# A change to a kernel

A Trainium2 kernel in raw Bass. Each change is traced through the code before it is run; then its result is given, and at the end why.

## The inputs

The reference program's inputs, by name, type and shape:

~~~text
x: float32 [8, 512, 256]
ctx_1024: float32 [8, 64, 256]
mask_BxSxS2_ff1: float32 [8, 512, 64]
L0_xattn_WQ: float32 [256, 256]
L0_xattn_bQ: float32 [256]
L0_xattn_WK: float32 [256, 256]
L0_xattn_bK: float32 [256]
L0_xattn_WV: float32 [256, 256]
L0_xattn_bV: float32 [256]
L0_xattn_Wp: float32 [256, 256]
L0_xattn_bp: float32 [256]
L0_ffn_W1: float32 [256, 1024]
L0_ffn_b1: float32 [1024]
L0_ffn_W2: float32 [1024, 256]
L0_ffn_b2: float32 [256]
L0_ffn_ln_gamma: float32 [256]
L0_ffn_ln_beta: float32 [256]
L0_ffn_Wr: float32 [256, 8]
L0_ffn_br: float32 [8]
~~~

## The kernel

This version passes the check below. Parts that the changes do not touch are left out, as marked.

~~~python
from contextlib import ExitStack
import concourse.bass as bass
from concourse import mybir
ALU = mybir.AluOpType
ACT = mybir.ActivationFunctionType
AX = mybir.AxisListType
F32 = mybir.dt.float32
F32R = mybir.dt.float32r
BF16 = mybir.dt.bfloat16
U16 = mybir.dt.uint16
U32 = mybir.dt.uint32
P = 128
# ... lines 13 to 19 left out
        self.handle, self.per = handle, per
    def at(self, batch, count=None):
        return (batch + 1) * self.per + (self.per if count is None else count)
def build_program(nc, x, ctx_in, mask, WQ, bQ, WK, bK, WV, bV, Wp, bp,
                  W1, b1, W2, b2, gamma, beta, Wr, br, out):
    B, S, D = x.shape
    CT = ctx_in.shape[1]
    F = W1.shape[1]
    E = Wr.shape[1]
    H = 16
    DK = D // H
    NT = S // P
    DC = D // P
    FC = F // P
    HH = H // 2
    R = S // H
    C = S // R
    CC = C // NT
    G = H // 2
    VW = 2 * DK + 2
    KC = B * CT // P
    QG = 4
    HP = P // 2
    assert (P, DC, R * C, HH * DK, 2 * CT, HH * CT) == (128, 2, S, P, P, 512)
# ... lines 44 to 51 left out
    def sb(name, shape, dt=F32):
        return ctx.enter_context(nc.sbuf_tensor(name, shape, dt))
# ... lines 54 to 57 left out
    def sem(name):
        return ctx.enter_context(nc.semaphore(name))
    signals = []
    key_of = [[0, 0, 1, 1], [0, 2, 1, 3]]
    ps_s, ps_l, ps_y, ps_m = (ctx.enter_context(nc.psum_tensor(f"ps_{n}", [P, 2, 512], F32)) for n in "slym")
    q_scr = nc.dram_tensor("q_scr", [2, B, H, DK, C, R], F32, kind="Internal").ap()
    v_scr = nc.dram_tensor("v_scr", [B, CT, D], F32, kind="Internal").ap()
    k_scr = nc.dram_tensor("k_scr", [B, CT, D], F32, kind="Internal").ap()
    kh_scr = nc.dram_tensor("kh_scr", [B, HP, 2 * QG * CT], F32, kind="Internal").ap()
    xt_scr = nc.dram_tensor("xt_scr", [B, P, DC * S], F32, kind="Internal").ap()
    acc_scr = nc.dram_tensor("acc_scr", [B, P, NT * (D + 1)], F32, kind="Internal").ap()
    def view(region, start, *shape):
        n = 1
        for d in shape:
            n *= d
        ap = region[:, start:start + n]
        if len(shape) == 1:
            return ap
        names = "abc"[:len(shape)]
        return ap.rearrange("p (" + " ".join(names) + ") -> p " + " ".join(names), **dict(zip(names[1:], shape[1:])))
    region_a = sb("region_a", [P, 6 * H * CT])
# ... lines 79 to 85 stand in the diff
    pT = view(region_a, 4 * H * CT, 2, G * P)
    wraw = view(region_b, 0, 2, WN)
    x2T = view(region_b, 0, DC, S)
    g = view(region_b, DC * S, 4, S)
    keep = view(region_b, DC * S + 4 * S, NT, D)
    cT = [view(r, 0, DC, B * CT) for r in region_c]
    kT = [view(r, DC * B * CT, DC, B * CT) for r in region_c]
    gs = [view(r, 0, 4, S) for r in region_c]
    wkv = [view(r, 0, 2, DC, D) for r in region_d]
    oT = [view(r, 0, DC, S) for r in region_d]
    ident = sb("ident", [P, P])
    ones = sb("ones", [P, P])
# ... lines 98 to 100 left out
    wqp = [sb(f"wqp_{n}", [P, 2, DC, D], F32R) for n in ("hi", "lo")]
# ... lines 102 to 104 left out
    w1s = [sb(f"w1_{n}", [P, DC * F], F32R) for n in ("hi", "lo")]
    w2s = [sb(f"w2_{n}", [P, FC * D], F32R) for n in ("hi", "lo")]
# ... lines 107 to 135 left out
    xa = sb("xa", [P, NT, D])
    x2 = sb("x2", [P, NT, D])
    mk = sb("mk", [P, NT, CT])
# ... lines 139 to 148 left out
    xh = [xa, sb("xh1", [P, NT, D])]
    xhT = [sb(f"xhT_{n}", [P, DC, S], F32R) for n in ("hi", "lo")]
    qn = [sb(f"qn_{n}", [P, DC, S], F32R) for n in ("hi", "lo")]
    qs = sb("qs", [P, QG, S], F32R)
    kbd = sb("kbd", [P, 2, QG, H // QG, CT], F32R)
    vbd = sb("vbd", [P, G, VW])
    w1p = [qs[:].rearrange("p m s -> p (m s)"), kbd[:].rearrange("p n m h k -> p (n m h k)")]
    w2p = [[t[:].rearrange("p c s -> p (c s)") for t in pair] for pair in (xhT, qn)]
    mx = sb("mx", [P, NT, H])
    rs = sb("rs", [P, 2, H])
    on = sb("on", [P, NT, D])
# ... lines 160 to 170 left out
    ld_w4 = [sem(f"ld_w{n}") for n in "qkvp"]
# ... lines 172 to 226 left out
    x_in = sig("x_in", 16)
# ... lines 228 to 234 left out
    ln = [dict(stats=sig(f"ln{n}_stats", NT), mean=sig(f"ln{n}_mean", NT), var=sig(f"ln{n}_var", 2),
               rstd=sig(f"ln{n}_rstd"), shift=sig(f"ln{n}_shift"), xhat=sig(f"ln{n}_xhat", NT)) for n in range(2)]
    xT_turned = sig("xT_turned")
    xT_hi = sig("xT_hi")
    xT_lo = sig("xT_lo")
    q_product = sig("q_product", DC)
    q_hi = sig("q_hi", DC)
    q_lo = sig("q_lo", DC)
    s_product = sig("s_product", NT * DC)
    s_masked = sig("s_masked", NT * DC)
# ... lines 245 to 285 left out
    def wait(eng, signal, batch, count=None):
        value = signal.at(batch, count)
        if not (isinstance(value, int) and value <= 0):
            eng.wait_ge(signal.handle, value)
# ... lines 290 to 323 left out
    def _(sp):
        def load_x(b):
            wait(sp, xT_turned, b - 1)
            sp.dma_start(xa[:], by_token(x[b])).then_inc(x_in.handle, 16)
# ... lines 328 to 332 left out
        def store_queries(b):
            for n, split in enumerate((q_hi, q_lo)):
# ... lines 335 to 338 left out
        def load_queries(b):
            wait(sp, q_out, b)
            wait(sp, s_product, b - 1)
            for n in range(2):
                sp.dma_start(qs[n * HP:(n + 1) * HP].bitcast(F32),
                             q_scr[n, b].rearrange("h d c r -> (h d) (c r)").rearrange("(m p) s -> p m s", p=HP)).then_inc(q_in.handle, 16)
        def load_context(b):
            wait(sp, s_product, b - 1)
            for n in range(2):
                for h in range(H // QG):
                    to = n * HP + DK * h
                    sp.dma_start(kbd[to:to + DK, :, :, h, :].rearrange("p n m k -> p (n m) k").bitcast(F32),
                                 kh_scr[b, DK * h:DK * h + DK].rearrange("p (n k) -> p n k", k=CT)).then_inc(k_in.handle, 16)
            wait(sp, s_masked, b - 1)
            load_mask(b)
            if not (isinstance(b, int) and b == 1):
                load_values(b)
        def load_values(b):
            wait(sp, o_product, b - 1)
            for o in range(2):
                sp.dma_start(vbd[CT * o:CT * o + CT, :, DK * o:DK * o + DK],
                             v_scr[b].rearrange("t (c d) -> (t c) d", d=DK).rearrange("(g o k) d -> o k g d", k=CT, o=2)[o]).then_inc(v_in.handle, 16)
        def load_mask(b):
            for cc in range(CC):
                sp.dma_start(mk[cc * R:(cc + 1) * R], by_query(mask[b], cc)).then_inc(mask_in.handle, 16)
# ... lines 364 to 369 left out
        def load_turned_keys(pair, *batches):
            sp.wait_ge(k_out[pair], 16)
            for b in batches:
                sp.dma_start(kk[CT * (b % 2):CT * (b % 2) + CT, b // 2].rearrange("k (h d) -> k h d", d=DK),
                             k_scr[b].rearrange("t (c d) -> (t c) d", d=DK).rearrange("(h k) d -> k h d", k=CT)).then_inc(kk_in[pair], 16)
        with nc.allow_non_contiguous_dma(reason="small vectors laid out by partition"):
            load_x(0)
            sp.dma_start(view(region_a, 0, DC, D), WQ.rearrange("(c p) n -> p c n", p=P)).then_inc(ld_w4[0], 16)
            for m in range(DC):
                sp.dma_start(bq[:, m:m + 1], bQ.rearrange("(c d a) -> d c a", d=DK, a=1)[m * (DK // DC):(m + 1) * (DK // DC)]).then_inc(ld_bq, 16)
            sp.dma_start(wraw[:, 0].rearrange("p (c f) -> p c f", c=DC), W1.rearrange("(c p) f -> p c f", p=P)).then_inc(ld_w[0], 16)
            sp.dma_start(brow[0:FC], b1.rearrange("(c p) -> c p", p=P)).then_inc(ld_b, 16)
            sp.dma_start(brow[FC:FC + DC], b2.rearrange("(c p) -> c p", p=P)).then_inc(ld_b, 16)
            sp.dma_start(gam[:], gamma.rearrange("(c p) -> p c", p=P)).then_inc(ld_route, 16)
# ... lines 384 to 395 stand in the diff
                         qn[1][:, m, :].rearrange("p (h r) -> p h r", r=R).bitcast(F32)).then_inc(q_out.handle, 16)
        sp.wait_ge(k_lo, 1)
# ... lines 398 to 409 stand in the diff
        load_x(2)
        sp.wait_ge(v_out, 16)
        for o in range(2):
            sp.dma_start(vbd[CT * o:CT * o + CT, :, DK * o:DK * o + DK],
                         v_scr[0].rearrange("t (c d) -> (t c) d", d=DK).rearrange("(g o k) d -> o k g d", k=CT, o=2)[o]).then_inc(v_in.handle, 16)
        load_turned_keys(1, 4, 5, 6, 7)
        store_queries(1)
        load_queries(1)
        load_row(2, bp)
        load_residual(0)
        sp.wait_ge(kh_out, 16 * 8)
# ... lines 421 to 424 left out
        for n in range(2):
            for m in range(QG):
                half_rows = slice(HP * (m % 2), HP * (m % 2) + HP)
                sp.dma_start(kh_scr.rearrange("b p (n m k) -> n m p b k", n=2, m=QG)[n, m][:, 4:B],
                             kT[n][half_rows, m // 2, 4 * CT:].rearrange("p (b k) -> p b k", k=CT).bitcast(F32)).then_inc(kh_out, 16)
# ... lines 430 to 439 left out
        def body(i, rnd, last=False, turn=False):
            if not isinstance(i, int) or i + 2 < B:
                load_x(i + 2)
            load_residual(i)
            if not last:
                store_queries(i + 1)
                load_queries(i + 1)
# ... lines 447 to 481 left out
        pipeline(sp, body, last_expert)
        wait(sp, ex[0]["acc_io"], B - 2)
        store(0)
        load_acc(1)
        with sp.Fori(2, B) as q:
            load_batch(q)
            store(q - 1)
            load_acc(q)
        store(B - 1)
        wait(sp, ex[1]["out_io"], B - 1)
    @block.tensor
# ... lines 493 to 504 stand in the diff
            wait(pe, xT_lo, b)
            if to is ps_s:
                wait(pe, pT_ready, b - 1, 2)
            for m in (range(DC) if only is None else only):
                for c in range(DC):
                    mm = three(pe, to[:, m, :], w_of(0, c, slice(m * P, (m + 1) * P)),
                               [t[:, c, :] for t in xhT], c == 0, c == DC - 1)
                mm.then_inc(q_product.handle, 1)
        def scores(b, j, m, first=False):
            if j == 0:
                wait(pe, q_in, b)
# ... lines 516 to 524 left out
            for g in (2 * m, 2 * m + 1):
                for n in range(2):
                    mm = pe.matmul(ps_s[:, m, (g % 2) * D:(g % 2) * D + D], qs[:, g, j * P:(j + 1) * P],
                                   kbd[:, n, g].rearrange("p h k -> p (h k)"), start=n == 0, stop=n == 1)
            mm.then_inc(s_product.handle, 1)
        def turn_probs(b, j, last=False, to=ps_s):
            wait(pe, p_exp, b, j + 1)
            if j == 0 and to is ps_y:
                pe.wait_ge(v_biased, KC)
            elif to is ps_y:
# ... lines 535 to 537 left out
            elif j == 1 and not last:
                wait(pe, xT_lo, b + 1)
            elif j == 2 and not last:
                wait(pe, q_lo, b + 1)
            else:
                wait(pe, pT_ready, b, j)
            for n in range(G):
                mm = pe.transpose(to[:, n // 4, (n % 4) * P:(n % 4 + 1) * P], sc[:, j, n * P:(n + 1) * P], ident[:])
            mm.then_inc(p_turned.handle, 1)
        def values(b, j):
# ... lines 548 to 553 left out
            for n in range(G):
                mm = pe.matmul(ps_m[:, 0, n * VW:(n + 1) * VW], pT[:, j % 2, n * P:(n + 1) * P], vbd[:, n, :],
                               start=True, stop=True)
            mm.then_inc(o_product.handle, 1)
        def turn_output(b, to=ps_s):
            wait(pe, o_norm, b)
            wait(pe, pT_ready, b)
            for c in range(DC):
                for t in range(NT):
                    mm = pe.transpose(to[:, c, t * P:(t + 1) * P], on[:, t, c * P:(c + 1) * P], ident[:])
            mm.then_inc(o_turned.handle, 1)
        def project(b, n, to=ps_s):
            if n == 0:
                if to is ps_l:
# ... lines 568 to 570 left out
            for t in (2 * n, 2 * n + 1):
                for c in range(DC):
                    mm = three(pe, to[:, t // 2, (t % 2) * D:(t % 2) * D + D],
                               [o[:, c, t * P:(t + 1) * P] for o in oT], w_of(1, c, slice(0, D)), c == 0, c == DC - 1)
            mm.then_inc(a_product.handle, 1)
        def turn_x2(b, to=ps_s):
            wait(pe, ln[1]["xhat"], b)
            wait(pe, x2_ready, b)
            if to is ps_s and (not isinstance(b, int) or b + 1 < B):
                wait(pe, s_masked, b + 1, 6)
            for c in range(DC):
                for t in range(NT):
                    mm = pe.transpose(to[:, c, t * P:(t + 1) * P], xh[1][:, t, c * P:(c + 1) * P], ident[:])
            mm.then_inc(x2_turned.handle, 1)
        def router(b, t):
            if t == 0:
                wait(pe, x2T_ready, b)
            for c in range(DC):
                mm = pe.matmul(ps_m[:, 0, t * E:(t + 1) * E], x2T[:, c, t * P:(t + 1) * P], gw[:, c, :],
                               start=c == 0, stop=c == DC - 1)
            if t == NT - 1:
                mm.then_inc(r_product.handle, 1)
        def hidden(e, b, f):
# ... lines 594 to 604 left out
            for c in range(DC):
                mm = three(pe, ps_l[:, f % 2, :], [w[:, c * F + f * P:c * F + (f + 1) * P] for w in (w1s, w1p)[e]],
                           [t[:, c, :] for t in x2s], c == 0, c == DC - 1)
            mm.then_inc(s["h_product"].handle, 1)
        def w2_of(e, f):
            if e == 0:
                return [w[:, f * D:(f + 1) * D] for w in w2s]
            return [w[2 * f // FC][:, f % (FC // 2) * D:(f % (FC // 2) + 1) * D] for w in w2p]
        def output(e, b, f):
# ... lines 614 to 619 left out
            for t in range(NT):
                mm = three(pe, ps_y[:, t // 2, (t % 2) * D:(t % 2) * D + D], [a[:, f % 4, t * P:(t + 1) * P] for a in gs],
                           w2_of(e, f), f == 0 and t % 2 == 0, f == FC - 1 and t % 2 == 1)
            mm.then_inc(s["y_step"].handle, 1)
        def count(k, s):
            wait(pe, below_step, k - 1)
            wait(pe, ind_ready, k, s + 1)
            for c in range(WN // P):
                mm = pe.matmul(ps_m[:, 1, s:s + 1], ind[s][:, c * P:(c + 1) * P], ones_bf[:, 0:1],
                               start=c == 0, stop=c == WN // P - 1)
            mm.then_inc(ind_counted.handle, 1)
        def total(k):
            wait(pe, cnt_ready, k)
            pe.matmul(ps_m[:, 1, NS:2 * NS], ones[:], cnt[:], start=True, stop=True).then_inc(total_ready.handle, 1)
        def project_context(n, pair, to, signal):
            for k in (2 * pair, 2 * pair + 1):
                for c in range(DC):
                    mm = three(pe, to[:, pair, (k % 2) * D:(k % 2) * D + D],
                               [t[:, c, k * P:(k + 1) * P] for t in cT], [w[:, n, c, :] for w in wkv],
                               c == 0, c == DC - 1)
            mm.then_inc(signal, 1)
        def turn_pair(pair, to, src):
            for k in (2 * pair, 2 * pair + 1):
                for c in range(DC):
                    mm = pe.transpose(to[:, pair, (2 * (k % 2) + c) * P:(2 * (k % 2) + c + 1) * P], src[:, k, c * P:(c + 1) * P], ident[:])
            return mm
# ... lines 646 to 651 left out
        project_context(0, 0, ps_l, k_product)
        turn_queries_input(0)
        pe.wait_ge(ld_b, 32)
        pe.transpose(ps_y[:, 0, 0:FC + DC], brow[:], ident[0:FC + DC, 0:FC + DC]).then_inc(b_turned, 1)
        pe.wait_ge(proj_lo[0], 1)
        queries(0)
        pe.wait_ge(route_w, 2 * DC)
        for c in range(DC):
            mm = pe.matmul(ps_m[:, 0, 0:E], ones[:], bw[:, c, :], start=c == 0, stop=c == DC - 1)
        mm.then_inc(route_sum, 1)
        pe.wait_ge(kk_in[0], 64)
        turn_pair(0, ps_l, kk).then_inc(k_turned, 1)
        pe.wait_ge(proj_lo[2], 1)
        pe.wait_ge(b_ready, 1)
# ... lines 666 to 687 stand in the diff
        scores(0, 3, 0)
        scores(0, 3, 1)
        for s in range(3):
            count(1, s)
        values(0, 1)
        turn_probs(0, 2, to=ps_y)
        total(1)
        values(0, 2)
        turn_probs(0, 3, to=ps_y)
        for s in range(3):
            count(2, s)
        values(0, 3)
        pe.wait_ge(kk_in[1], 64)
        wait(pe, q_lo, 1)
        turn_pair(1, ps_l, kk).then_inc(k_turned, 1)
        total(2)
# ... lines 704 to 708 left out
        total(3)
        pe.wait_ge(proj_lo[3], 1)
        project(0, 0, ps_l)
        project(0, 1, ps_l)
# ... lines 713 to 718 left out
        total(4)
        turn_x2(0, ps_l)
# ... lines 721 to 724 left out
        total(5)
        for t in range(NT):
            router(0, t)
        def body(i, rnd, last=False, turn=False):
# ... lines 729 to 739 left out
            def t(n):
                if (n or not turn) and not (n and last):
                    total(k + n)
# ... lines 743 to 752 left out
            if not last:
                turn_queries_input(i + 1)
# ... lines 755 to 757 left out
            total(p)
# ... lines 759 to 762 left out
            if not last:
                queries(i + 1)
# ... lines 765 to 817 left out
                    pe.wait_ge(pw_lo, 2)
                if f >= 3:
                    output(e, b, f - 3)
            for f in range(FC - 3, FC):
                output(e, b, f)
        def last_expert():
            expert_alone(0, B - 1)
        pipeline(pe, body, last_expert)
        pe.wait_ge(pw_lo, 1)
        wait(pe, ex[0]["g_hi"], B - 1)
        expert_alone(1, 0)
        with pe.Fori(1, B) as b:
# ... lines 830 to 839 stand in the diff
                wait(act, q_product, b, m + 1)
                act.activation(qn[0][:, m, :], ps_s[:, m, :], ACT.Identity, bias=bq[:, m:m + 1]).then_inc(q_hi.handle, 1)
        def probs(b, j):
            wait(act, s_shifted, b, j + 1)
            act.activation(sc[:, j, :], sc[:, j, :], ACT.Exp).then_inc(p_exp.handle, 1)
        def sum_signs(k, rnd):
            wait(act, cand_step, k - 1)
            act.activation(ind[3][:], key[:, key_of[rnd][3], :], ACT.Sign, bias=cand[:, 3:4], scale=-1.0,
                           accum_out=signs[:]).then_inc(signs_summed.handle, 1)
        def turned(b, j, src=ps_s):
            wait(act, p_turned, b, j + 1)
            wait(act, o_product, b if j >= 2 else b - 1, j - 1 if j >= 2 else j + 3)
            act.activation(pT[:, j % 2, :], src[:].rearrange("p a b -> p (a b)"), ACT.Copy).then_inc(pT_ready.handle, 1)
        def high_output(b, src=ps_s):
            wait(act, o_turned, b)
            wait(act, a_product, b - 1)
            act.activation(oT[0], src[:], ACT.Copy).then_inc(oT_hi.handle, 1)
        def copy_x2(b, src=ps_s):
# ... lines 858 to 861 left out
            act.activation(x2T, src[:], ACT.Copy).then_inc(x2T_ready.handle, 1)
# ... lines 863 to 865 left out
        def gelu(e, b, f):
            s = ex[e]
            wait(act, s["h_product"], b, f + 1)
            wait(act, s["g_lo"], b if f >= 4 else b - 1, f - 3 if f >= 4 else f + 5)
            act.activation(g[:, f % 4, :], ps_l[:, f % 2, :], ACT.Gelu_apprx_tanh,
                           bias=bias[:, e, f:f + 1]).then_inc(s["gelu"].handle, 1)
            wait(act, s["y_step"], b if f >= 4 else b - 1, f - 3 if f >= 4 else f + 5)
            act.activation(gs[0][:, f % 4, :], ps_l[:, f % 2, :], ACT.Gelu_apprx_tanh,
                           bias=bias[:, e, f:f + 1]).then_inc(s["g_hi"].handle, 1)
        def high_x2(b):
            wait(act, x2T_ready, b)
            wait(act, ex[0]["h_product"], b - 1)
# ... lines 878 to 884 stand in the diff
            for c in range(DC):
                act.activation(dst[:, c], src[:, c], ACT.Copy).then_inc(proj_hi[n], 1)
        def high_pair(pair, dst, src, turned_signal, signal):
            act.wait_ge(turned_signal, pair + 1)
            cols = dst[:, :, 2 * pair * P:2 * pair * P + 2 * P].rearrange("p c (k t) -> p k c t", t=P)
            act.activation(cols, src[:, pair, :].rearrange("p (k c t) -> p k c t", k=2, c=DC), ACT.Copy).then_inc(signal, 1)
        def normalise(b, n=0, dst=xa, src=xa):
            s = ln[n]
            wait(act, s["shift"], b)
            for t in range(NT):
                act.activation(dst[:, t, :], src[:, t, :], ACT.Identity, bias=shiftby[n][:, t:t + 1],
                               scale=rstd[n][:, t:t + 1]).then_inc(s["xhat"].handle, 1)
        def store_split_keys(n, *parts):
            for m in parts:
                half_rows = slice(HP * (m % 2), HP * (m % 2) + HP)
                act.dma_start(kh_scr.rearrange("b p (n m k) -> n m p b k", n=2, m=QG)[n, m][:, 1:4],
                              kT[n][half_rows, m // 2, CT:4 * CT].rearrange("p (b k) -> p b k", k=CT).bitcast(F32)).then_inc(kh_out, 16)
        def lower_halves(n):
            low_half = wraw[:, n, :].bitcast(U16).rearrange("p (n two) -> p n two", two=2)[:, :, 0]
            act.activation(key[:, 2 + n, :], low_half, ACT.Copy).then_inc(key_lower, 1)
        def first_queries(b, m, src, store=False):
            wait(act, q_out, b - 1)
            wait(act, q_product, b, m + 1)
            act.activation(qn[0][:, m, :], src[:, m, :], ACT.Identity, bias=bq[:, m:m + 1]).then_inc(q_hi.handle, 1)
            if store:
                wait(act, q_hi, b, m + 1)
                act.dma_start(q_scr[0, b].rearrange("h d c r -> (d c) h r")[m * P:(m + 1) * P],
                              qn[0][:, m, :].rearrange("p (h r) -> p h r", r=R).bitcast(F32)).then_inc(q_out.handle, 16)
        act.dma_start(ctxt[:], ctx_in.rearrange("b t d -> (b t) d").rearrange("(k p) d -> p k d", p=P)).then_inc(ld_ctx, 16)
        for n, w, row in ((1, WK, bK), (2, WV, bV)):
            act.dma_start(view(region_a, n * DC * D, DC, D), w.rearrange("(c p) n -> p c n", p=P)).then_inc(ld_w4[n], 16)
            act.dma_start(rows[:, n - 1, :], row.rearrange("(a d) -> a d", a=1).to_broadcast([P, D])).then_inc(ld_row[n - 1], 16)
        high_pair(0, cT[0], ps_m, ctx_turned, ctx_hi)
        high_projection(1, wkv[0][:, 0])
        high_pair(1, cT[0], ps_m, ctx_turned, ctx_hi)
        high_projection(0, wqp[0][:, 0])
        normalise(0)
        high_queries_input(0)
        high_projection(2, wkv[0][:, 1])
        act.wait_ge(ld_w[0], 16)
        act.activation(w1s[0][:], wraw[:, 0, :], ACT.Copy).then_inc(w_hi, 1)
        act.wait_ge(k_out[0], 16)
        for b in (2, 3):
            act.dma_start(kk[CT * (b % 2):CT * (b % 2) + CT, b // 2].rearrange("k (h d) -> k h d", d=DK),
                          k_scr[b].rearrange("t (c d) -> (t c) d", d=DK).rearrange("(h k) d -> k h d", k=CT)).then_inc(kk_in[0], 16)
        act.wait_ge(ld_bq, 16 * DC)
        first_queries(0, 0, ps_s, True)
        first_queries(0, 1, ps_s, True)
        high_pair(0, kT[0], ps_l, k_turned, k_hi)
        act.wait_ge(k_hi, 1)
# ... lines 935 to 961 stand in the diff
        probs(0, 2)
        sum_signs(1, 0)
        turned(0, 2, ps_y)
        store_split_keys(1, 2, 3)
        probs(0, 3)
        turned(0, 3, ps_y)
        sum_signs(2, 0)
        high_pair(1, kT[0], ps_l, k_turned, k_hi)
        high_output(0, ps_y)
        sum_signs(3, 0)
        lower_halves(0)
        sum_signs(4, 0)
        lower_halves(1)
        normalise(0, 1, xh[1], x2)
        sum_signs(5, 0)
        act.wait_ge(w_lo, 8)
        copy_x2(0, ps_l)
# ... lines 979 to 983 left out
        def body(i, rnd, last=False, turn=False):
# ... lines 985 to 993 left out
            if not last:
                high_queries_input(i + 1)
# ... lines 996 to 1016 left out
            if last:
                wait(act, ln[1]["shift"], i)
                for t in range(NT):
                    act.activation(xh[1][:, t, :], x2[:, t, :], ACT.Identity, bias=shiftby[1][:, t:t + 1],
# ... lines 1021 to 1030 left out
        def last_expert():
            router_exp(B - 1)
            for f in range(FC):
                gelu(0, B - 1, f)
                if f == 1:
                    act.wait_ge(pw_ready, 2)
                    for h in range(2):
                        act.activation(w1p[0][:, h * F:(h + 1) * F], wagain[0][h], ACT.Copy).then_inc(pw_hi, 1)
                if f == 6:
                    act.wait_ge(pw_ready, 4)
                    for h in range(2):
                        act.activation(w2p[0][h], wagain[1][h], ACT.Copy).then_inc(pw_hi, 1)
# ... lines 1043 to 1050 left out
    def _(pool):
        pool.memset(ident[:], 0.0).then_inc(consts_ready, 1)
        pool.wait_ge(consts_ready, 1)
        pool.affine_select(out=ident[:], in_=ident[:], compare_op=ALU.not_equal, fill=1.0, base=0,
# ... lines 1055 to 1062 left out
        pool.memset(vbd[0:CT, :, 2 * DK:2 * DK + 1], root).then_inc(eye_ready, 1)
        pool.wait_ge(eye_ready, 3)
        pool.memset(vbd[CT:P, :, 2 * DK + 1:2 * DK + 2], root).then_inc(eye_ready, 1)
# ... lines 1066 to 1073 left out
        def normalise(n, b, src, *tiles):
            s = ln[n]
            if 0 in tiles:
                wait(pool, s["shift"], b)
                wait(pool, xT_turned if n == 0 else x2_turned, b - 1)
                pool.tensor_tensor(tick[:], mhalf[:, 0:1], mhalf[:, 0:1], ALU.add)
            for t in tiles:
                pool.tensor_scalar(xh[n][:, t, :], src[:, t, :], rstd[n][:, t:t + 1], shiftby[n][:, t:t + 1],
                                   ALU.mult, ALU.add).then_inc(s["xhat"].handle, 1)
        def shift(b, j):
            wait(pool, s_max, b, j + 1)
            m = sc[:, j, :].rearrange("p (h k) -> p h k", k=CT)
            pool.tensor_tensor(m, m, mx[:, j, :].unsqueeze(2).to_broadcast([P, H, CT]), ALU.subtract).then_inc(s_shifted.handle, 1)
# ... lines 1087 to 1098 left out
            i = pool.tensor_tensor(x2[:, t, :], x2[:, t, :], bpb, ALU.add)
            if t == NT - 1:
                i.then_inc(xr_biased.handle, 1)
        def low_part(e, b, f):
            s = ex[e]
            wait(pool, s["g_hi"], b, f + 1)
            wait(pool, s["y_step"], b if f >= 4 else b - 1, f - 3 if f >= 4 else f + 5)
            pool.tensor_tensor(gs[1][:, f % 4, :], g[:, f % 4, :], gs[0][:, f % 4, :].bitcast(F32), ALU.subtract).then_inc(s["g_lo"].handle, 1)
        def low_weights(n, ws, *pieces):
            pool.wait_ge(w_hi, n + 1)
            for f in pieces:
                cols = slice(f * (WN // 4), (f + 1) * (WN // 4))
# ... lines 1111 to 1121 stand in the diff
        for t in range(NT):
            bias_residual(0, t)
        rsqrt(0, 2)
        normalise(0, 2, xa, 0, 1, 2, 3)
        shift(1, 0)
        rsqrt(1, 0)
        router_rsqrt(0)
        shift(1, 1)
        def body(i, rnd, last=False, turn=False):
            more = not isinstance(i, int) or i + 2 < B
            def low(f):
                low_part(0, i - 1, f)
# ... lines 1134 to 1140 left out
            if more:
                normalise(0, i + 2, xa, 0)
# ... lines 1143 to 1146 left out
            if more:
                normalise(0, i + 2, xa, 1)
            low(3)
            if more:
                normalise(0, i + 2, xa, 2, 3)
# ... lines 1152 to 1154 left out
            if not last:
                normalise(1, i, x2, 0, 1)
                shift(i + 1, 0)
                normalise(1, i, x2, 2, 3)
# ... lines 1159 to 1167 left out
    def _(dve):
        def split(dst, src, hi_signal, hi_value, lo_signal):
            dve.tensor_copy(dst[0], src).then_inc(hi_signal, 1)
            dve.wait_ge(hi_signal, hi_value)
            dve.tensor_tensor(dst[1], src, dst[0].bitcast(F32), ALU.subtract).then_inc(lo_signal, 1)
        def stats(n, b, src):
            s = ln[n]
            for t in range(NT):
                dve.bn_stats(stat[:, t, :], src[:, t, :]).then_inc(s["stats"].handle, 1)
            wait(dve, s["stats"], b)
            dve.memset(carry[:], 0.0)
            for t in range(NT):
                dve.bn_aggr(mv[n][:, t, :], stat[:, t, :]).then_inc(s["mean"].handle, 1)
# ... lines 1181 to 1189 stand in the diff
                dve.scalar_tensor_tensor(qn[1][:, m, :], src[:, m, :], bq[:, m:m + 1], qn[0][:, m, :].bitcast(F32),
                                         ALU.add, ALU.subtract).then_inc(q_lo.handle, 1)
        def low_x2(b):
            wait(dve, ex[0]["x2_hi"], b)
            dve.tensor_tensor(x2s[1][:], x2T, x2s[0][:].bitcast(F32), ALU.subtract).then_inc(ex[0]["x2_lo"].handle, 1)
        def mask_scores(b, j, n):
            m = sc[:, j, :].rearrange("p (h k) -> p h k", k=CT)
            if j == 0 and n == 0:
                wait(dve, mask_in, b)
            wait(dve, p_turned, b - 1, j + 1)
            wait(dve, s_product, b, DC * j + n + 1)
            dve.tensor_tensor(m[:, n * HH:(n + 1) * HH], ps_s[:, n, :].rearrange("p (h k) -> p h k", k=CT),
                              mk[:, j, :].unsqueeze(1).to_broadcast([P, HH, CT]), ALU.mult).then_inc(s_masked.handle, 1)
        def top_scores(b, j):
            wait(dve, s_masked, b, DC * (j + 1))
            dve.tensor_reduce(mx[:, j, :], sc[:, j, :].rearrange("p (h k) -> p h k", k=CT), AX.X, ALU.max).then_inc(s_max.handle, 1)
# ... lines 1206 to 1218 left out
        def low_output(b, src=ps_s):
            wait(dve, oT_hi, b)
            dve.tensor_tensor(oT[1], src[:], oT[0].bitcast(F32), ALU.subtract).then_inc(oT_lo.handle, 1)
        def add_residual(b, src=ps_s):
            wait(dve, xr_biased, b)
            for n in range(2):
                wait(dve, a_product, b, n + 1)
                half_x2 = x2[:, 2 * n:2 * n + 2, :].rearrange("p t d -> p (t d)")
                dve.tensor_tensor(half_x2, src[:, n, :], half_x2, ALU.add).then_inc(x2_ready.handle, 1)
# ... lines 1228 to 1234 left out
        def logits(b):
# ... lines 1236 to 1243 left out
            dve.tensor_tensor(lg[:], lg[:], over(lmx[:]), ALU.subtract).then_inc(r_step.handle, 1)
# ... lines 1245 to 1290 left out
        def counts(k):
            wait(dve, total_ready, k - 1)
            wait(dve, sind_ready, k)
            dve.tensor_reduce(cnt[:, 4:NS], sind[:], AX.X, ALU.add).then_inc(cnt_ready.handle, 1)
            wait(dve, ind_counted, k)
            dve.tensor_copy(cnt[:, 0:3], ps_m[:, 1, 0:3]).then_inc(cnt_ready.handle, 1)
            wait(dve, signs_summed, k)
            dve.tensor_scalar(cnt[:, 3:4], signs[:], 0.5, float(WN // 2), ALU.mult, ALU.add).then_inc(cnt_ready.handle, 1)
        def decide(k):
            wait(dve, total_ready, k)
            totals = ps_m[:, 1, NS:2 * NS]
            dve.tensor_tensor(fail[:], totals, ranks[:], ALU.is_lt).then_inc(failed.handle, 1)
            wait(dve, failed, k)
            wait(dve, low_step, k - 1)
            wait(dve, half_step, k - 1)
            dve.scalar_tensor_tensor(cand[:], fail[:], half[:, 0:1], low, ALU.mult, ALU.add).then_inc(cand_step.handle, 1)
            dve.tensor_tensor(fcnt[:], totals, fail[:], ALU.mult).then_inc(below_step.handle, 1)
            wait(dve, cand_step, k)
            dve.tensor_scalar(low, cand[:], half[:, 1:2], None, ALU.subtract).then_inc(low_step.handle, 1)
            wait(dve, below_step, k)
            dve.tensor_tensor(below, below, fcnt[:], ALU.max)
            wait(dve, low_step, k)
            dve.tensor_scalar(half[:], half[:], 0.5, None, ALU.mult).then_inc(half_step.handle, 1)
# ... lines 1314 to 1337 left out
        def start_second_round():
            for s, (sk, v) in enumerate(small):
                mark = smark[:, s, sk]
                dve.tensor_scalar(mark, skey[:, s, sk], prefix[:, 4 + s:5 + s], 65535.0, ALU.not_equal, ALU.mult).then_inc(key_mark, 1)
                dve.wait_ge(key_mark, 6 + s)
                dve.tensor_tensor(skey[:, s, sk], mark, halfword(bias[:, 0, v], 0), ALU.max).then_inc(key_ready, 1)
            dve.tensor_copy(thr[:, :, 1], prefix[:]).then_inc(thr_ready, 1)
            dve.tensor_tensor(ranks[:], ranks[:], below, ALU.subtract).then_inc(state_ready, 1)
            dve.wait_ge(thr_ready, 1)
            dve.wait_ge(state_ready, NS + 7)
            start_round(BITS[1])
            dve.wait_ge(state_ready, NS + 12)
# ... lines 1350 to 1356 stand in the diff
            for c in range(DC):
                i = dve.tensor_tensor(lo[:, c], src[:, c], hi[:, c].bitcast(F32), ALU.subtract)
            i.then_inc(proj_lo[n], 1)
        def low_pair(pair, dst, src, hi_signal, signal):
            dve.wait_ge(hi_signal, pair + 1)
            hi, lo = (t[:, :, 2 * pair * P:2 * pair * P + 2 * P].rearrange("p c (k t) -> p k c t", t=P) for t in dst)
            dve.tensor_tensor(lo, src[:, pair, :].rearrange("p (k c t) -> p k c t", k=2, c=DC), hi.bitcast(F32), ALU.subtract).then_inc(signal, 1)
        def bias_context(pair, dst, src, row, product, signal):
            dve.wait_ge(product, pair + 1)
            for k in (2 * pair, 2 * pair + 1):
                dve.tensor_tensor(dst[:, k, :], src[:, pair, (k % 2) * D:(k % 2) * D + D], row, ALU.add).then_inc(signal, 1)
# ... lines 1368 to 1371 left out
        wait(dve, x_in, 0)
        stats(0, 0, xa)
        low_pair(0, cT, ps_m, ctx_hi, ctx_lo)
        low_projection(1, wkv[0][:, 0], wkv[1][:, 0])
        low_projection(0, wqp[0][:, 0], wqp[1][:, 0])
        low_pair(1, cT, ps_m, ctx_hi, ctx_lo)
        dve.wait_ge(ld_row[0], 16)
        bias_context(0, kvk, ps_l, bkb, k_product, k_biased)
        low_queries_input(0)
        dve.wait_ge(b_turned, 1)
        dve.tensor_copy(bias[:, 0, :], ps_y[:, 0, 0:FC + DC]).then_inc(b_ready, 1)
        low_projection(2, wkv[0][:, 1], wkv[1][:, 1])
        keys_of(0)
        low_queries(0, ps_s, (0,))
        dve.wait_ge(ld_route, 64)
        for c in range(DC):
            dve.tensor_scalar(bw[:, c, :], wr[:, c, :], bet[:, c:c + 1], None, ALU.mult).then_inc(route_w, 1)
# ... lines 1389 to 1396 stand in the diff
            dve.tensor_scalar(skey[:, s, sk], halfword(bias[:, 0, v], 1), 0x7FFF, None, ALU.bitwise_and).then_inc(key_ready, 1)
        for s, r in enumerate(RANKS):
            dve.memset(ranks[:, s:s + 1], float(r)).then_inc(state_ready, 1)
        start_round(BITS[0])
        dve.wait_ge(route_sum, 1)
        dve.tensor_tensor(rc[:], ps_m[:, 0, 0:E], brb[:], ALU.add).then_inc(route_ready, 1)
        dve.wait_ge(ld_row[1], 16)
        for pair in range(2):
            bias_context(pair, kvv, ps_y, bvb, v_product, v_biased)
        bias_context(1, kvk, ps_l, bkb, k_product, k_biased)
        keys_of(1)
# ... lines 1408 to 1423 stand in the diff
        mask_scores(0, 2, 1)
        top_scores(0, 2)
        dve.wait_ge(k_out[0], 16)
        dve.wait_ge(k_out[1], 16)
        normalise_output(0, 0)
        mask_scores(0, 3, 0)
        mask_scores(0, 3, 1)
        top_scores(0, 3)
        counts(1)
        normalise_output(0, 1)
        decide(1)
        compares(2, 0)
        normalise_output(0, 2)
        wait(dve, x_in, 2)
        stats(0, 2, xa)
        counts(2)
        normalise_output(0, 3)
        decide(2)
        compares(3, 0)
        low_pair(1, kT, ps_l, k_hi, k_lo)
        low_output(0, ps_y)
        counts(3)
        mask_scores(1, 0, 0)
        mask_scores(1, 0, 1)
        decide(3)
        compares(4, 0)
        top_scores(1, 0)
        add_residual(0, ps_l)
        stats(1, 0, x2)
        counts(4)
# ... lines 1454 to 1458 left out
        decide(4)
        compares(5, 0)
        top_scores(1, 2)
        counts(5)
# ... lines 1463 to 1465 left out
        decide(5)
# ... lines 1467 to 1494 left out
        def low_gelu(e, b, f):
# ... lines 1496 to 1498 left out
            dve.tensor_tensor(gs[1][:, f % 4, :], g[:, f % 4, :], gs[0][:, f % 4, :].bitcast(F32), ALU.subtract).then_inc(s["g_lo"].handle, 1)
        def low_weights(n):
            for h in range(2):
                hi, lo = ([w[:, h * F:(h + 1) * F] for w in w1p], [w[h] for w in w2p])[n]
                dve.wait_ge(pw_hi, 2 * n + h + 1)
                i = dve.tensor_tensor(lo, wagain[n][h], hi.bitcast(F32), ALU.subtract)
            i.then_inc(pw_lo, 1)
# ... lines 1506 to 1511 left out
        def body(i, rnd, last=False, turn=False):
# ... lines 1513 to 1519 left out
            def cnts(n):
                if (n or not turn) and not (n and last):
                    counts(k + n)
            def dec(n):
                if (n or not turn) and not (n and last):
                    decide(k + n)
# ... lines 1526 to 1538 left out
            counts(p)
            if not last:
                low_queries_input(i + 1)
            decide(p)
# ... lines 1543 to 1545 left out
            if not isinstance(i, int) or i + 2 < B:
                wait(dve, x_in, i + 2)
                stats(0, i + 2, xa)
# ... lines 1549 to 1578 left out
            stats(1, i, x2)
# ... lines 1580 to 1600 left out
        def last_expert():
# ... lines 1602 to 1606 left out
            low_weights(0)
# ... lines 1608 to 1617 left out
            low_weights(1)
# ... lines 1619 to 1652 left out
~~~

## The check

Each version is built for the chip and then run in the instruction-level simulator with its race detector on. The run must end, and the outputs must be finite and agree with the reference within bounds. A version can fail by a data race, a semaphore race, a deadlock, NaN or inf, wrong values, a read of memory that it has not written, or a refusal by the build. The simulator fills memory that was never written with NaN and refuses most reads of bytes that still belong to an earlier tile.

## Change 1, to the kernel above

~~~diff
--- before.py
+++ after.py
@@ -79,7 +79,8 @@
     region_b = sb("region_b", [P, 2 * WN])
     region_c = [sb(f"region_c_{n}", [P, 4 * S], F32R) for n in ("hi", "lo")]
     region_d = [sb(f"region_d_{n}", [P, DC * S], F32R) for n in ("hi", "lo")]
-    stage = view(region_a, 0, 4 * DC * D)
+    def stage(n):
+        return view(region_a, n * DC * D if n < 3 else 3 * H * CT, DC * D)
     ctxt = view(region_a, 4 * DC * D, KC, D)
     kvv = view(region_a, 4 * H * CT, KC, D)
     sc = view(region_a, 0, NT, H * CT)
@@ -384,12 +385,10 @@
             sp.dma_start(bet[:], beta.rearrange("(c p) -> p c", p=P)).then_inc(ld_route, 16)
             sp.dma_start(wr[:], Wr.rearrange("(c p) e -> p c e", p=P)).then_inc(ld_route, 16)
             sp.dma_start(brb[:], br.rearrange("(a e) -> a e", a=1).to_broadcast([P, E])).then_inc(ld_route, 16)
+            load_mask(0)
         store_keys(0)
-        load_x(1)
         load_turned_keys(0, 0, 1)
         sp.dma_start(wraw[:, 1].rearrange("p (c d) -> p c d", c=FC), W2.rearrange("(c p) d -> p c d", p=P)).then_inc(ld_w[1], 16)
-        sp.dma_start(view(region_a, 3 * DC * D, DC, D), Wp.rearrange("(c p) n -> p c n", p=P)).then_inc(ld_w4[3], 16)
-        load_mask(0)
         for m in range(DC):
             wait(sp, q_lo, 0, m + 1)
             sp.dma_start(q_scr[1, 0].rearrange("h d c r -> (d c) h r")[m * P:(m + 1) * P],
@@ -398,12 +397,14 @@
         for half_rows in range(2):
             sp.dma_start(kh_scr[0].rearrange("p (n a o k) -> n o p a k", n=2, a=2, o=2)[1, half_rows],
                          kT[1][HP * half_rows:HP * half_rows + HP, :, 0:CT].bitcast(F32)).then_inc(kh_first, 16)
+        load_x(1)
+        load_queries(0)
         sp.wait_ge(kh_first, 64)
         sp.wait_ge(eye_ready, 5)
         for h in range(H // QG):
             sp.dma_start(kbd[DK * h:DK * h + DK, :, :, h, :].rearrange("p n m k -> p (n m) k").bitcast(F32),
                          kh_scr[0, DK * h:DK * h + DK].rearrange("p (n k) -> p n k", k=CT)).then_inc(k_in.handle, 16)
-        load_queries(0)
+        sp.dma_start(view(region_a, 3 * H * CT, DC, D), Wp.rearrange("(c p) n -> p c n", p=P)).then_inc(ld_w4[3], 16)
         sp.wait_ge(v_biased, KC)
         sp.dma_start(v_scr.rearrange("b t d -> (b t) d").rearrange("(k p) d -> p k d", p=P), kvv[:]).then_inc(v_out, 16)
         store_keys(1)
@@ -493,12 +494,12 @@
     def _(pe):
         def w_of(n, c, cols):
             return [w[:, n, c, cols] for w in wqp]
-        def turn_queries_input(b, free=None):
+        def turn_queries_input(b, free=None, to=ps_s):
             wait(pe, ln[0]["xhat"], b)
             wait(pe, *(free or (pT_ready, b - 1, 1)))
             for c in range(DC):
                 for t in range(NT):
-                    mm = pe.transpose(ps_s[:, c, t * P:(t + 1) * P], xh[0][:, t, c * P:(c + 1) * P], ident[:])
+                    mm = pe.transpose(to[:, c, t * P:(t + 1) * P], xh[0][:, t, c * P:(c + 1) * P], ident[:])
             mm.then_inc(xT_turned.handle, 1)
         def queries(b, to=ps_s, only=None):
             wait(pe, xT_hi, b)
@@ -666,22 +667,21 @@
         for pair in range(2):
             project_context(1, pair, ps_y, v_product)
         project_context(0, 1, ps_l, k_product)
-        turn_queries_input(1, (q_lo, 0))
         pe.wait_ge(consts_ready, 5)
         for s in range(3):
             count(0, s)
-        wait(pe, xT_lo, 1)
+        wait(pe, q_lo, 0)
         scores(0, 0, 0)
         scores(0, 0, 1)
+        total(0)
         pe.wait_ge(k_biased, KC)
-        queries(1, ps_l, (0,))
+        turn_queries_input(1, (q_lo, 0), ps_l)
         scores(0, 1, 0)
         scores(0, 1, 1)
-        total(0)
-        queries(1, ps_l, (1,))
         turn_probs(0, 0, to=ps_y)
         scores(0, 2, 0)
         scores(0, 2, 1)
+        queries(1, ps_l)
         pe.wait_ge(route_ready, 1)
         values(0, 0)
         turn_probs(0, 1, to=ps_y)
@@ -830,10 +830,10 @@
             expert_alone(1, b)
     @block.scalar
     def _(act):
-        def high_queries_input(b):
+        def high_queries_input(b, src=ps_s):
             wait(act, xT_turned, b)
             wait(act, q_product, b - 1)
-            act.activation(xhT[0][:], ps_s[:], ACT.Copy).then_inc(xT_hi.handle, 1)
+            act.activation(xhT[0][:], src[:], ACT.Copy).then_inc(xT_hi.handle, 1)
         def high_queries(b):
             wait(act, q_out, b - 1)
             for m in range(DC):
@@ -878,7 +878,7 @@
             act.activation(x2s[0][:], x2T, ACT.Copy).then_inc(ex[0]["x2_hi"].handle, 1)
         def high_projection(n, dst):
             act.wait_ge(ld_w4[n], 16)
-            src = stage[:, n * DC * D:(n + 1) * DC * D].rearrange("p (c d) -> p c d", d=D)
+            src = stage(n).rearrange("p (c d) -> p c d", d=D)
             if n == 0:
                 src = src.rearrange("p c (h d) -> p c d h", d=DK)
                 dst = dst.rearrange("p c (d h) -> p c d h", d=DK)
@@ -935,27 +935,27 @@
         for half_rows in range(2):
             act.dma_start(kh_scr[0].rearrange("p (n a o k) -> n o p a k", n=2, a=2, o=2)[0, half_rows],
                           kT[0][HP * half_rows:HP * half_rows + HP, :, 0:CT].bitcast(F32)).then_inc(kh_first, 16)
-        normalise(1)
         act.wait_ge(kh_first, 64)
         act.wait_ge(eye_ready, 5)
         for h in range(H // QG):
             act.dma_start(kbd[HP + DK * h:HP + DK * h + DK, :, :, h, :].rearrange("p n m k -> p (n m) k").bitcast(F32),
                           kh_scr[0, DK * h:DK * h + DK].rearrange("p (n k) -> p n k", k=CT)).then_inc(k_in.handle, 16)
-        high_queries_input(1)
         act.wait_ge(ld_w[1], 16)
         act.activation(w2s[0][:], wraw[:, 1, :], ACT.Copy).then_inc(w_hi, 1)
-        high_projection(3, wqp[0][:, 1])
         act.wait_ge(state_ready, NS + 5)
         act.wait_ge(key_ready, 6)
         sum_signs(0, 0)
-        first_queries(1, 0, ps_l)
         act.wait_ge(k_lo, 1)
+        normalise(1)
         probs(0, 0)
-        first_queries(1, 1, ps_l)
-        store_split_keys(0, 0, 1)
+        high_queries_input(1, ps_l)
+        high_projection(3, wqp[0][:, 1])
         act.wait_ge(v_out, 16)
         turned(0, 0, ps_y)
         probs(0, 1)
+        first_queries(1, 0, ps_l)
+        store_split_keys(0, 0, 1)
+        first_queries(1, 1, ps_l)
         store_split_keys(0, 2, 3)
         turned(0, 1, ps_y)
         store_split_keys(1, 0, 1)
@@ -1111,11 +1111,14 @@
                 pool.tensor_tensor(ws[1][:, cols], wraw[:, n, cols], ws[0][:, cols].bitcast(F32), ALU.subtract).then_inc(w_lo, 1)
         rsqrt(0, 0)
         low_weights(0, w1s, 0, 1)
+        low_weights(0, w1s, 2, 3)
+        low_weights(1, w2s, 0)
         rsqrt(0, 1)
-        low_weights(0, w1s, 2, 3)
-        low_weights(1, w2s, 0, 1, 2, 3)
+        low_weights(1, w2s, 1)
         shift(0, 0)
+        low_weights(1, w2s, 2)
         shift(0, 1)
+        low_weights(1, w2s, 3)
         shift(0, 2)
         shift(0, 3)
         pool.wait_ge(ld_row[2], 16)
@@ -1181,9 +1184,9 @@
             wait(dve, s["mean"], b)
             dve.tensor_scalar(var[n][:], mv[n][:, :, 1], EPS, None, ALU.add).then_inc(s["var"].handle, 1)
             dve.tensor_scalar(nmean[n][:], mv[n][:, :, 0], -1.0, None, ALU.mult).then_inc(s["var"].handle, 1)
-        def low_queries_input(b):
+        def low_queries_input(b, src=ps_s):
             wait(dve, xT_hi, b)
-            dve.tensor_tensor(xhT[1][:], ps_s[:], xhT[0][:].bitcast(F32), ALU.subtract).then_inc(xT_lo.handle, 1)
+            dve.tensor_tensor(xhT[1][:], src[:], xhT[0][:].bitcast(F32), ALU.subtract).then_inc(xT_lo.handle, 1)
         def low_queries(b, src=ps_s, blocks=range(DC)):
             for m in blocks:
                 wait(dve, q_hi, b, m + 1)
@@ -1350,7 +1353,7 @@
             dve.wait_ge(key_ready, 14)
         def low_projection(n, hi, lo):
             dve.wait_ge(proj_hi[n], DC)
-            src = stage[:, n * DC * D:(n + 1) * DC * D].rearrange("p (c d) -> p c d", d=D)
+            src = stage(n).rearrange("p (c d) -> p c d", d=D)
             if n == 0:
                 src = src.rearrange("p c (h d) -> p c d h", d=DK)
                 hi, lo = (w.rearrange("p c (d h) -> p c d h", d=DK) for w in (hi, lo))
@@ -1389,8 +1392,6 @@
             dve.tensor_scalar(gw[:, c, :], wr[:, c, :], gam[:, c:c + 1], None, ALU.mult).then_inc(route_w, 1)
         low_queries(0, ps_s, (1,))
         low_pair(0, kT, ps_l, k_hi, k_lo)
-        wait(dve, x_in, 1)
-        stats(0, 1, xa)
         dve.wait_ge(b_ready, 1)
         dve.wait_ge(key_mark, 1)
         for s, (sk, v) in enumerate(small):
@@ -1408,16 +1409,18 @@
         dve.wait_ge(state_ready, NS + 5)
         dve.wait_ge(key_ready, 6)
         compares(0, 0)
-        low_queries_input(1)
-        low_projection(3, wqp[0][:, 1], wqp[1][:, 1])
+        wait(dve, x_in, 1)
+        stats(0, 1, xa)
+        counts(0)
         mask_scores(0, 0, 0)
         mask_scores(0, 0, 1)
         top_scores(0, 0)
-        counts(0)
+        decide(0)
         mask_scores(0, 1, 0)
         mask_scores(0, 1, 1)
         top_scores(0, 1)
-        decide(0)
+        low_queries_input(1, ps_l)
+        low_projection(3, wqp[0][:, 1], wqp[1][:, 1])
         low_queries(1, ps_l)
         compares(1, 0)
         mask_scores(0, 2, 0)
~~~

### Trace

1. Hunks in diff order.
- `stage` becomes a function; part 3 moves to `region_a` column 3*H*CT.
- SP: `load_mask(0)` moves early. `load_x(1)` and `load_queries(0)` move after the kT stores. The Wp load goes to the new place, after the kbd loads.
- PE: `turn_queries_input` gains `to`. Batch 1 is turned into ps_l after `total(0)`, `scores(0,0,*)` now waits q_lo, and `queries(1, ps_l)` is whole and later.
- ACT: `high_queries_input` gains `src`, `stage(n)` is used, and `normalise(1)`, `high_projection(3)`, `first_queries(1,*)` and the key stores are reordered.
- Pool: `low_weights` pieces interleave with `rsqrt(0, 1)` and the shifts.
- DVE: `low_queries_input` gains `src`, `stage(n)` is used, and `stats(0,1)`, `counts(0)`, `decide(0)` and `low_projection(3)` are reordered.

2. Sizes. The asserts give D=256, CT=64, DK=16, H=16; `to[:, m, :]` with 512 columns gives S=512, NT=4, R=32. Writes such as `kk[..., b // 2]` up to b=7 give KC=4. So H*CT=1024 and `region_a` has 6144 columns. Parts 0..2 lie at 0..1536, ctxt at 2048..3072, kvv at 4096..5120, and sc[:, j] at 1024*j. Part 3 was 1536..2048, inside sc[:,1]; it is now 3072..3584, inside sc[:,3]. SP writes `view(region_a, 3 * H * CT, DC, D)`, the same columns that `stage(3)` returns.

3. Does anything else live in 3072..4096 then? ctxt ends at 3072 and kvv starts at 4096. The definitions of kvk and kk are left out. DVE waits `k_out[0]` and `k_out[1]` directly before `normalise_output(0, 0)`, which points to kvk sharing storage with the output tile rather than sc. kk is loaded for batches 4..7 and read by `turn_pair(1, ps_l, kk)` after `values(0, 3)`, which depends on scores written by `mask_scores(0, 3, *)`. A kk in sc[:,3] would already be destroyed in the passing version, so it is elsewhere.

4. Can `mask_scores` overwrite Wp before it is read? The first writer of sc[:,3] is `mask_scores(0, 3, 0)` on DVE. Ahead of it on DVE stands `low_projection(3)`, which does `dve.wait_ge(proj_hi[n], DC)`: both ACT copies are finished, and its own reads are covered by the s_masked wait in `top_scores(0, 2)`, which stands between the two. Part 2 at 1024..1536 was consumed by `low_projection(2)` far above. Closed.

5. ps_s at `scores(0, 0, *)`. The old wait `xT_lo, 1` covered batch 1's turned input in ps_s; that input is no longer there. The last ps_s readers are `first_queries(0, m, ps_s)` and `low_queries(0, ps_s)`. `wait(pe, q_lo, 0)` needs 2, and each q_lo increment follows its q_hi. Both banks are free. The inner waits of `scores` (516-524) are left out; their s_masked producers keep the order j=0, 1, 2, 3.

6. ps_l when batch 1 is turned into both banks. Bank 0 held the turned keys, read by `high_pair(0)` and `low_pair(0, kT, ps_l...)`. The scores just before need k_in, whose loads wait kh_first 64, whose low stores follow `k_lo`. Bank 1 held `project_context(0, 1)`, read by `bias_context(1, kvk...)`; PE waits `k_biased, KC`. The `(q_lo, 0)` argument replaces the pT_ready default. Both banks are clear.

7. ps_l from turned input to queries. ACT `high_queries_input(1, ps_l)` waits xT_turned=2, and DVE subtracts after xT_hi=2. PE `queries(1, ps_l)` waits xT_hi and xT_lo at 2 before overwriting. ACT reads bank m after q_product 2+m+1, and DVE reads it after q_hi 2+m+1, so ACT and DVE never share a bank while PE writes the other. `turn_pair(1, ps_l, kk)` waits q_lo for batch 1. The Trainium skill's PSUM page makes same-bank access by two engines an error; here each handover has a wait.

8. Could the reordered queues lock?
- SP: `load_x(1)` waits xT_turned=1, given long before. `load_queries(0)` waits q_out=64: two ACT stores issued before ACT's kh_first wait, and two SP stores above. SP's kT low stores are issued before these waits, so ACT's kh_first 64 is reachable.
- ACT: w2s copy (w_hi=2), then `sum_signs(0, 0)`, which needs only DVE set-up, then `normalise(1)`.
- Pool: `low_weights(1, w2s, 0)` needs w_hi=2, produced ahead of `normalise(1)`, then `rsqrt(0, 1)`. No loop.
- DVE: compares, `stats(0,1)`, then `counts(0)`, which needs PE `count(0,s)` and signs_summed=1; both come before any PE or ACT wait on batch 1.

9. Continuing. PE scores(0,0,*) run, then `total(0)` after cnt_ready. DVE masks j=0, then `decide(0)` finds total_ready=1. PE waits xhat for batch 1, which needs stats, rsqrt and normalise, all reachable. PE runs scores(0,1,*), DVE masks them, and PE `turn_probs(0,0)` needs p_exp=1, from s_shifted=1, from s_max=1. PE scores(0,2,*) need masks of j=1, which DVE does before `low_queries_input(1, ps_l)`. PE `queries(1)` then runs. DVE `low_projection(3)` waits proj_hi from ACT, directly after `high_queries_input(1)`.

10. Last leg. ACT `turned(0,0)` needs v_out, and SP issues that store before `load_x(2)`. `probs(0, 1)` needs `shift(0, 1)`, behind `low_weights(1, w2s, 2)`, already satisfied. Then `first_queries(1, 0)` has q_product=3 from PE. DVE `low_queries(1)` waits q_hi for that. SP `load_x(2)` waits xT_turned=2, and v_in for `values(0, 0)` follows it; xT_turned depends on nothing SP does later. The chain ends.

11. Counting state. `counts(0)` reads signs and ps_m bank 1 after ind_counted; `total(0)` writes only after cnt_ready; `decide(0)` reads after total_ready. `compares` and `sum_signs(1,0)` are behind cand_step. w_lo still collects 8 pieces, each with disjoint columns.

12. Other moved data. xa is overwritten by `load_x(1)` after PE turned batch 0, and by batch 2 after batch 1 was turned. xhT[0] is rewritten after q_product 0. qn is rewritten after q_out 0, q_lo following q_hi. mk and qs are first written by their own DMAs and read behind mask_in and q_in. `load_mask` is defined above its new call. Operands keep their engines and types; ps_l has ps_s's shape.

13. Weighing: the riskiest new access is Wp in sc[:,3], closed by the proj_hi wait and the s_masked wait in `top_scores(0, 2)`, both on DVE ahead of `mask_scores(0, 3, 0)`; next is ps_l for batch 1, closed by k_biased and xT_lo. The residual risk is in left-out waits. The forecast is a pass.

Verdict before the run: it passes the check (chance of passing: 87 in 100).

### Result

The version passed the check.

## Why change 1 passed

A near version failed with a data race:

~~~text
RaceCondition: Single-core race (core 0)
WRITE(region_a) without proper synchronization with prior op WRITE(region_a) that updates ld_wp to 16, but this WRITE only waited on ld_wp >= 0. The prior op is SDMA packets on HWDGE queue of SP (qSPDynamicHW) engines 0,1,2,3,4,5,6,7,8,9,10,11,12,13,14,15 (#30 on engine 0).
Prior Instruction I-206 :  SP DMACopy out=[dt.float32@region_a_set+1536:[[6144, 128], [256, 2], [1, 256]]] in=[dt.float32@in_L0_xattn_Wp_set:[[256, 128], [32768, 2], [1, 256]]] queue=qSPDynamicHW mode=Copy oob_is_err=True cce_op=AluOpType.bypass single_packet=False ant_dge_precooked=True  update:S[ld_wp]+=16
[cut]
~~~

From that version to this one (the hunks that bear on the fault; 2 others are left out):

~~~diff
--- before.py
+++ after.py
@@ -80,5 +80,6 @@
     region_c = [sb(f"region_c_{n}", [P, 4 * S], F32R) for n in ("hi", "lo")]
     region_d = [sb(f"region_d_{n}", [P, DC * S], F32R) for n in ("hi", "lo")]
-    stage = view(region_a, 0, 4 * DC * D)
+    def stage(n):
+        return view(region_a, n * DC * D if n < 3 else 3 * H * CT, DC * D)
     ctxt = view(region_a, 4 * DC * D, KC, D)
     kvv = view(region_a, 4 * H * CT, KC, D)
@@ -403,6 +405,5 @@
             sp.dma_start(kbd[DK * h:DK * h + DK, :, :, h, :].rearrange("p n m k -> p (n m) k").bitcast(F32),
                          kh_scr[0, DK * h:DK * h + DK].rearrange("p (n k) -> p n k", k=CT)).then_inc(k_in.handle, 16)
-        load_x(1)
-        sp.dma_start(view(region_a, 3 * DC * D, DC, D), Wp.rearrange("(c p) n -> p c n", p=P)).then_inc(ld_w4[3], 16)
+        sp.dma_start(view(region_a, 3 * H * CT, DC, D), Wp.rearrange("(c p) n -> p c n", p=P)).then_inc(ld_w4[3], 16)
         sp.wait_ge(v_biased, KC)
         sp.dma_start(v_scr.rearrange("b t d -> (b t) d").rearrange("(k p) d -> p k d", p=P), kvv[:]).then_inc(v_out, 16)
@@ -878,5 +879,5 @@
         def high_projection(n, dst):
             act.wait_ge(ld_w4[n], 16)
-            src = stage[:, n * DC * D:(n + 1) * DC * D].rearrange("p (c d) -> p c d", d=D)
+            src = stage(n).rearrange("p (c d) -> p c d", d=D)
             if n == 0:
                 src = src.rearrange("p c (h d) -> p c d h", d=DK)
@@ -1350,5 +1354,5 @@
         def low_projection(n, hi, lo):
             dve.wait_ge(proj_hi[n], DC)
-            src = stage[:, n * DC * D:(n + 1) * DC * D].rearrange("p (c d) -> p c d", d=D)
+            src = stage(n).rearrange("p (c d) -> p c d", d=D)
             if n == 0:
                 src = src.rearrange("p c (h d) -> p c d h", d=DK)
~~~

The easiest break was the staging place of `Wp`. The asserts and shapes give H*CT = 1024 and DC*D = 512, so `sc[:, j]` starts at column 1024*j. The near version loaded `Wp` at 1536..2047 (`region_a_set+1536`), the upper half of `sc[:, 1]`. `mask_scores(0, 1, 1)` writes exactly those columns.

With `low_projection(3, ...)` after that call, DVE had no wait covering the load. The message says so: a write to `region_a` "only waited on ld_wp >= 0". The part shown does not name the later instruction; likely it is `mask_scores(0, 1, 1)`. In the starting kernel `low_projection(3, ...)` stood before all score masking, and its `dve.wait_ge(proj_hi[n], DC)` followed ACT's `act.wait_ge(ld_w4[n], 16)`.

This version puts the load and `stage(3)` at 3072..3583. Their first score writer is `mask_scores(0, 3, 0)`, later on DVE than `low_projection(3, ...)`. That wait covers the DMA and both ACT reads; the s_masked wait in `top_scores(0, 2)`, ahead of the mask, covers DVE's own read. The deciding rule comes from code and message: an overwrite must be ordered behind the earlier write's completion and its readers.

The chip result of this version is not run. The Trainium skill's DMA page likewise requires the full completion count before landed data is relied on.

The trace in hindsight. Step 4 decided it: `low_projection(3)` and its `proj_hi` wait precede `mask_scores(0, 3, 0)`. Step 2 has the right columns.

The printed `at` adds `(batch + 1) * self.per` to the count, so the values that the trace gives for per-batch signals are each one batch's share too low. Step 5, "`wait(pe, q_lo, 0)` needs 2": the value is 4. Step 7, "q_product 2+m+1": it is 4+m+1. Step 10, "q_product=3 from PE": it is 5. The same slip is in the values given for `q_hi`, `xT_turned`, `xT_hi`, `xT_lo`, `q_out`, `signs_summed`, `total_ready`, `p_exp`, `s_shifted` and `s_max` in steps 7 to 10; `q_hi`, for example, is 4+m+1, not 2+m+1. The one-batch offset must be supplied in left-out lines and leaves the relative order intact.

Step 3 guessed the homes of `kvk` and `kk`; steps 5 and 9 leaned on left-out waits in `scores`. The pass settles these doubts for the simulator.

To carry over. When score writes are moved ahead of the last read of weights staged in the same region, compute which score columns the staging covers. Then check that their first new writer follows the load's completion and both readers.
